# A change to a kernel

A Trainium2 kernel in Tile. Each change is traced through the code before it is run; then its result is given, and at the end why.

## The kernel

This version passes the check below. Parts that the changes do not touch are left out, as marked.

~~~python
import math
from contextlib import ExitStack
import concourse.bass as bass
import concourse.tile as tile
from concourse import mybir
from concourse.masks import make_identity
from concourse._compat import with_exitstack
F32 = mybir.dt.float32
F16 = mybir.dt.float16
BF16 = mybir.dt.bfloat16
AF = mybir.ActivationFunctionType
OP = mybir.AluOpType
AX = mybir.AxisListType
P = 128
QR = 32
NQR = P // QR
# ... lines 17 to 39 left out
):
    nc = tc.nc
    B, N, D = x.shape
    NT = N // P
    NE = e_l0.shape[1]
    NK = NE // P
    NQ = B // 2
    const = ctx.enter_context(tc.tile_pool(name="const", bufs=1))
# ... lines 48 to 50 left out
    work = ctx.enter_context(tc.tile_pool(name="work", bufs=4))
    bounce = ctx.enter_context(tc.tile_pool(name="bounce", bufs=4, space=bass.MemoryType.DRAM))
    def bank(name):
        return psum.tile([P, 512], F32, tag="bank", name=name)
    def tiles(ap):
        return ap.rearrange("p (t f) -> p t f", f=D)
    def blk(t):
        return slice(t * P, (t + 1) * P)
    def square_tile(name):
        return const.tile([P, NT, N], F32, tag="square", name=name, bufs=4)
# ... lines 61 to 68 left out
    adj_s = square_tile("adj_s")
# ... lines 70 to 72 left out
    xq, xt = [], []
# ... lines 74 to 77 left out
    for _ in range(NQ // 4):
# ... lines 79 to 90 left out
    def spread(w, n):
        return w[:, None, :].to_broadcast([P, n, D])
    load_x(0)
    load_x(1)
    w0 = const.tile([P, 2, D], F32, name="w0")
    nc.sync.dma_start(w0, w_l0.rearrange("o f g -> f o g"))
    ecol = const.tile([P, NK], F32, name="ecol")
    nc.sync.dma_start(ecol, e_l0.rearrange("o (k p) -> p (o k)", p=P))
    elast = const.tile([P, 1], F32, name="elast")
    nc.sync.dma_start(elast, bass.AP(tensor=e_l0.tensor, offset=e_l0.offset + NE - 1, ap=[[0, P], [1, 1]]))
# ... lines 101 to 107 left out
    th = load_rows(theta, "th")
    b1 = load_bcast(bias_l1, "b1")
# ... lines 110 to 112 left out
    phi1b = const.tile([P, 1], F32, name="phi1b")
# ... lines 114 to 117 left out
    last = ctx.enter_context(tc.tile_pool(name="last", bufs=1))
    prep_scope = ExitStack()
    prep = prep_scope.enter_context(tc.tile_pool(name="prep", bufs=1))
    by_source = tc.manual_schedule(engines={mybir.EngineType.PE, mybir.EngineType.DVE,
                                            mybir.EngineType.Activation, mybir.EngineType.Pool})
    by_source.__enter__()
    cols = prep.tile([P, N], F16, name="cols")
    nc.gpsimd.iota(cols, pattern=[[1, N]], base=0, channel_multiplier=0,
                   allow_small_or_imprecise_dtypes=True)
    rows = prep.tile([P, NT], F32, name="rows")
    nc.gpsimd.iota(rows, pattern=[[P, NT]], base=0, channel_multiplier=1,
# ... lines 129 to 136 stand in the diff
    minus_half = const.tile([P, NT, 2], F32, name="minus_half")
    nc.vector.memset(minus_half, -0.5)
    zero = const.tile([P, 1], F32, name="zero")
    nc.vector.memset(zero, 0.0)
    ones = const.tile([P, P], F32, name="ones")
    nc.vector.memset(ones, 1.0)
    upto = prep.tile([P, NT, N], F16, name="upto")
    for t in range(NT):
        nc.vector.tensor_scalar(upto[:, t, :], cols, rows[:, t : t + 1], None, OP.is_ge)
    shift, scale = {}, {}
    def ln_stats(q):
        for _ in stats_steps(q):
            pass
    def stats_steps(q, powers=False):
        st = stats.tile([P, NT, 2, 3], F32, tag="bn", name=f"bn_{q}", bufs=4)
        for k in range(NT):
            b, t = divmod(2 * k, NT)
            nc.vector.bn_stats(st[:, k].rearrange("p e s -> p (e s)"),
                               xt[q][:, b, t : t + 2, :].rearrange("p t f -> p f t"))
            yield
        sd = stats.tile([P, NT, 2], F32, tag="sd", name=f"sd_{q}", bufs=4)
        rs = stats.tile([P, NT, 2], F32, tag="rs", name=f"rs_{q}")
        sh = stats.tile([P, NT, 2], F32, tag="sh", name=f"sh_{q}")
        if powers:
            nc.gpsimd.tensor_scalar(sd, st[:, :, :, 2], 1.0 / D, EPS, OP.mult, OP.add)
            nc.gpsimd.tensor_tensor(rs, sd, minus_half, OP.pow)
            nc.gpsimd.tensor_mul(sh, st[:, :, :, 1], rs)
            nc.gpsimd.tensor_scalar(sh, sh, -1.0, None, OP.mult)
        else:
            nc.scalar.activation(sd, st[:, :, :, 2], AF.Sqrt, bias=eps, scale=1.0 / D)
            yield
# ... lines 168 to 173 left out
    def normed_tile(q):
        return work.tile([P, 2, NT, D], F32, tag="h", name=f"h_{q}", bufs=3)
# ... lines 176 to 182 left out
    def normed(q):
        h = normed_tile(q)
        for _ in normed_steps(q, h):
            pass
        return h
    def feature_major(name):
        return work.tile([P, NQR, 2, P], F32, tag="hT", name=name, bufs=4)
    def pe_steps(h, name, hT, copy=nc.scalar.copy):
        ps = [bank(f"p_{name}_{b}") for b in range(2)]
        for b in range(2):
            for t in range(NT):
                nc.tensor.transpose(ps[b][:, blk(t)], h[:, b, t, :], ident)
        yield
        for b, p in enumerate(ps):
            copy(hT[:, :, b, :].rearrange("p b (a c) -> p b a c", c=QR), crossed(p))
    def transposed(h, name):
        done = {}
        for _ in turn_steps(h, name, done):
            pass
        return done[name]
    def turn_steps(h, name, done):
        hb = late.tile([P, NQR, 2, NT, QR], F32, tag="hb", name=f"hb_{name}", bufs=2)
        for b in range(2):
            nc.vector.transpose(hb[:, :, b].rearrange("p j t r -> p t j r"),
                                h[:, b].rearrange("p t (j c) -> p t j c", c=QR))
            yield
        d = bounce.tile([NQR, QR, NQR, 2 * P], F32, tag="d", name=f"d_{name}")
        for i in range(NQR):
            nc.sync.dma_start(d[:, :, i, :].rearrange("j c e -> c j e"),
                              hb[i * QR : (i + 1) * QR].rearrange("c j b t r -> c j (b t r)"))
        hT = feature_major(name)
        nc.sync.dma_start(hT.rearrange("p i b n -> p (i b n)"), d.rearrange("j c i e -> (j c) (i e)"))
        done[name] = hT
    H = N // 2
    sums = {}
# ... lines 218 to 224 stand in the diff
                              (a21, OP.subtract, a11, a21), (s4, OP.subtract, a12, s2)):
            tc.keep_in_program_order(eng.tensor_tensor(out, p, q, op))
            yield
# ... lines 228 to 234 stand in the diff
                                             (a21, a21, 0, 0, True), (s4, s2, 2, 0, True)):
            for k in range(2):
                b = pt[bank_of + k][:, half * H : half * H + H]
                if out is s1:
                    nc.vector.tensor_add(out[:, k], b, p[:, k])
                elif first:
                    nc.vector.tensor_sub(out[:, k], b, p[:, k])
                else:
                    nc.vector.tensor_sub(out[:, k], p[:, k], b)
    def right_blocks(half, name, engs):
        right = {}
        for _ in right_steps(half, name, engs, right):
            pass
        return right
# ... lines 249 to 259 stand in the diff
            engs[i].tensor_sub(t[i], p, q)
            yield
    ORDER = ((1, "a", True), (6, "c", True), (5, "d", True), (7, "c", False), (2, "a", False),
             (4, "c", False), (3, "d", False))
    def products(name, form, left, right, evict):
        banks = {}
        for k, g, first in ORDER:
            if first:
                banks[g] = bank(f"p_{name}_{g}")
            form(banks[g], left[k], right[k], first)
            evict(k, banks[g])
            yield
    def by_feature(p, a, b, first):
        for k in range(2):
            nc.tensor.matmul(p[:, :H], b[:, k, :], a[:, k, :], start=(first and k == 0),
                             stop=(k == 1), skip_group_check=True)
    def by_token(p, a, b, first):
        for i in range(2):
            for k in range(2):
                nc.tensor.matmul(p[:, i * 2 * D : (i + 1) * 2 * D], a[:, k, blk(i)], b[:, k],
                                 start=(first and i == 0 and k == 0), stop=(k == 1),
# ... lines 281 to 287 stand in the diff
                nc.scalar.copy(m1[0], p)
            elif k == 6:
                nc.vector.tensor_add(m1[1], p, m1[0])
            elif k == 7:
                nc.vector.tensor_add(m1[2], p, m1[0])
            elif k == 5:
                return
            elif k == 2:
                nc.scalar.copy(dst[:, 0, :H], p)
            elif k == 4:
                nc.vector.tensor_add(dst[:, 0, H:], p, m1[0])
            elif k == 3:
                nc.vector.tensor_add(dst[:, 1, :H], p, m1[1])
        def evict2(k, p):
            evict(k, p)
            if k == 5:
                held.append(p)
            if k == 7:
                nc.vector.tensor_add(dst[:, 1, H:], held[0][:, :H], m1[2])
        held = []
        return products(name, by_feature, left, right, evict2)
    def at(hT, b):
        return lambda t: hT[:, t, b, :]
    def columns(xT):
        return lambda t: xT[:, blk(t)]
    def projected(name, *terms):
        p = bank(name)
        for t in range(NT):
            for i, (hT, w) in enumerate(terms):
                nc.tensor.matmul(p[:, blk(t)], hT(t), w, start=(i == 0),
                                 stop=(i == len(terms) - 1))
        return tiles(p)
    def quad_tile(name):
        return work.tile([P, 2, 2 * N + 2 * NT], F32, tag="quad", name=name, bufs=2)
    def bias(r):
        x11 = xq[r][:, :, 0, 0:2, :]
        nc.gpsimd.tensor_add(x11, x11, b0[:, None, None, :].to_broadcast([P, 2, 2, D]))
    g, rights = {}, {}
    def project_steps(q, hT, copy=nc.scalar.copy):
        r, w = divmod(q, 2)
        if w == 0:
            if r % 3 == 2:
                g[r] = square_tile(f"g_{r}").rearrange("p t (b w f) -> p t b w f", b=2, w=2)
            else:
                t = quad_tile(f"g_{r}").rearrange("p w e -> p (w e)")[:, : 4 * N]
                g[r] = t.rearrange("p (t b w f) -> p t b w f", t=NT, b=2, w=2)
        pg = [projected(f"p_g_{q}_{b}", (at(hT, b), w0[:, 1, :])) for b in range(2)]
        yield
        for b in range(2):
            copy(g[r][:, :, b, w, :], pg[b])
    def right_of(r):
        rights[r] = {}
        return right_steps(lambda J, b: g[r][:, 2 * J : 2 * J + 2, b], f"g_{r}", [nc.gpsimd] * 4, rights[r])
    def go(steps, n=99):
        for _ in range(n):
            if next(steps, steps) is steps:
                return
    def transpose_rows(banks, src, t):
# ... lines 346 to 361 stand in the diff
        nc.vector.tensor_scalar(m[:, t, :], adj_s[:, t, :], 0.0, None, OP.is_gt, OP.add,
                                accum_out=rc[:, t : t + 1])
    rch = prep.tile([P, NT], F16, name="rch")
    nc.vector.tensor_copy(rch, rc)
# ... lines 366 to 378 stand in the diff
            nc.tensor.matmul(pi[:, t : t + 1], upto[:, s, blk(t)], rch[:, s : s + 1],
                             start=(s == 0), stop=(s == t))
    pc = bank("p_count")
    for t in range(NT):
        nc.tensor.matmul(pc, rch[:, t : t + 1].to_broadcast([P, P]), upto[:, t, :],
                         start=(t == 0), stop=(t == NT - 1))
    incl = prep.tile([P, NT], F32, name="incl")
    nc.vector.tensor_copy(incl, pi[:, :NT])
    before = prep.tile([P, NT], F32, name="before")
# ... lines 388 to 401 stand in the diff
            nc.tensor.matmul(pg[kk], of_row[:, t, blk(kk)], m[:, t, :], start=(t == 0), stop=(t == NT - 1))
    for kk in range(NK):
# ... lines 404 to 410 stand in the diff
    at_col = prep.tile([P, NK, N], BF16, name="at_col")
    at_part = prep.tile([P, 3, NK, N], BF16, name="at_part")
    ecoln = prep.tile([P, NK], F32, name="ecoln")
    nc.gpsimd.tensor_scalar(ecoln, ecol, -1.0, None, OP.mult)
    parts = []
    for i in range(3):
        eh = prep.tile([P, NK], BF16, name=f"eh_{i}")
        nc.gpsimd.tensor_copy(eh, ecoln)
        part = prep.tile([P, NK], F32, name=f"part_{i}")
        nc.gpsimd.tensor_copy(part, eh)
        if i < 2:
# ... lines 422 to 434 stand in the diff
    for kk in range(NK):
        w = prep.tile([P, N], F32, tag="scan", name=f"scan_{kk}", bufs=1)
        nc.vector.tensor_tensor_scan(w, pg[kk], zero.to_broadcast([P, N]), bk[:, kk : kk + 1], OP.add, OP.add)
        s = prep.tile([P, N], F16, tag="scr", name=f"scr_c{kk}", bufs=2)
# ... lines 439 to 454 stand in the diff
    nc.tensor.transpose(p[:, blk(0)], qw, ident)
# ... lines 456 to 461 stand in the diff
        nc.vector.tensor_scalar(at_row[:, kk, :], cols, row_of[:, kk : kk + 1], None, OP.is_equal)
        nc.vector.tensor_scalar(at_col[:, kk, :], cols, col_of[:, kk : kk + 1], -1.0, OP.is_equal, OP.mult)
    for kk in range(NK):
        for i in range(3):
            nc.vector.tensor_scalar(at_part[:, i, kk, :], cols, col_of[:, kk : kk + 1],
                                    parts[i][:, kk : kk + 1], OP.is_equal, OP.mult)
    diag = prep.tile([P, NT, P], F32, name="diag")
    least = prep.tile([P, NT], F32, name="least")
    total = prep.tile([P, NT], F32, name="total")
    scores = {}
# ... lines 472 to 479 stand in the diff
                nc.tensor.matmul(pv, at_row[:, kk, blk(t)], at_part[:, i, kk, :], start=(kk == 0 and i == 0),
                                 stop=(kk == NK - 1 and i == 2))
# ... lines 482 to 493 stand in the diff
        own = split(att[:, t, :])[:, :, t, :]
        d = diag[:, t, :].rearrange("p (b c) -> p b c", c=QR)
        nc.gpsimd.tensor_mul(d, own, ident.rearrange("p (b c) -> p b c", c=QR))
        nc.gpsimd.tensor_sub(own, own, d)
    for t in range(NT):
        score_rows(t)
    next(turned[1])
    next(project[0])
    p_qk = bank("p_qk")
# ... lines 503 to 511 stand in the diff
    scaled_rows(NT - 1, us[-1])
    next(project[0], None)
    nc.scalar.copy(qk, p_qk[:, :D])
    pt = [bank(f"p_attT_{j}") for j in range(NT)]
    transpose_rows(pt, att, 0)
    next(project[1])
    transpose_rows(pt, att, 1)
    transpose_rows(pt, att, 2)
    transpose_rows(pt, att, 3)
    go(ln[2], NT + 1)
# ... lines 522 to 534 stand in the diff
    late = ctx.enter_context(tc.tile_pool(name="late", bufs=4))
# ... lines 536 to 542 stand in the diff
        else:
            nc.gpsimd.tensor_mul(split(s), src, split(scale))
        return s
    def loads(r):
        if r == NQ // 2 - 1:
            x_tile(last, 1)
# ... lines 549 to 558 stand in the diff
        go(normed_steps(q, h[q]))
    def turn(q):
        if q not in turning:
            turning[q] = turn_steps(h[q], f"hT0_{q}", hT)
# ... lines 563 to 590 stand in the diff
                nc.vector.tensor_add(u[1], pv, u[0])
            elif k == 5:
                held["d"] = pv
            elif k == 7:
                nc.vector.tensor_add(u[2], pv, u[0])
                nc.vector.tensor_add(u[2], held["d"], u[2])
            elif k == 2:
                diagonal(p, 0, 0, False)
                nc.vector.tensor_add(x_of(0, 0), of_pairs(pv), x_of(0, 0))
            elif k == 4:
                diagonal(p, 1, 0, False)
                nc.vector.tensor_add(x_of(1, 0), of_pairs(pv), x_of(1, 0))
            elif k == 3:
                diagonal(p, 0, 1, False)
                nc.vector.tensor_add(x_of(0, 1), of_pairs(pv), x_of(0, 1))
        def add(I, b, i):
            nc.gpsimd.tensor_add(x_of(I, b), x_of(I, b), of_pairs(u[i]))
        more = r + 1 < NQ // 2
        nothing = iter(())
        stats_a, stats_c = ahead.get(A + 5, nothing), ahead.get(C + 5, nothing)
        own_a, own_c = own.pop(A - 2, nothing), own.pop(C - 2, nothing)
# ... lines 612 to 645 stand in the diff
            if i == 0:
                if C + 2 < NQ:
                    go(turn(C + 2))
                if A + 4 < NQ:
                    normalise(A + 4)
                diagonal_of(r, 1)
                add(1, 0, 0)
            elif i == 1:
                add(0, 1, 1)
                if more:
                    go(projection(A + 2))
# ... lines 657 to 662 left out
            elif i == 3:
                add(1, 1, 2)
                if C + 4 < NQ:
                    normalise(C + 4)
                if r >= 3:
                    go(sums_ahead, 2)
            elif i == 4:
                if A + 4 < NQ:
                    go(turn(A + 4))
            elif i == 5:
                if more:
                    go(projection(C + 2))
                    go(right_of(r + 1))
                    diagonal_of(r + 1, 0)
                go(stats_c, NT + 1)
                go(own_c, NT)
            elif i == 6:
# ... lines 680 to 697 stand in the diff
        round0(NQ // 2 - 1)
# ... lines 699 to 729 stand in the diff
        if r not in values:
            values[r] = quad_tile(f"qkh_hv_{r}")
        return values[r][:, b]
    def layer2(q):
        h = normed(q)
        yield
        hT = transposed(h, f"hT2_{q}")
        yield
        yield
# ... lines 739 to 745 stand in the diff
        right = right_blocks(lambda J, b: feat[b][:, 2 * J : 2 * J + 2, :], f"feat_{q}", [nc.gpsimd] * 4)
# ... lines 747 to 754 stand in the diff
                xi = xt[q][:, b, i : i + 2, :]
                tc.keep_in_program_order(nc.gpsimd.tensor_add(xi, xi, spread(phi2b, 2)))
        yield
        h1T = msgT
        for b in range(2):
            ph = bank(f"p_phi1_{q}_{b}")
            nc.tensor.matmul(ph, phi1[:, 1, :], hT[:, :, b, :], start=True, stop=False)
            nc.tensor.matmul(ph, phi1[:, 0, :], msgT[:, b], start=False, stop=True)
            nc.scalar.activation(crossed(h1T[:, b]), split(ph), AF.Relu, bias=phi1b)
        yield
        for b in range(2):
            po = projected(f"p_l2_{q}_{b}", (columns(h1T[:, b]), phi2))
            nc.vector.tensor_add(xt[q][:, b], po, xt[q][:, b])
        ln_stats(q)
    def layer3(q):
        h = normed(q)
        yield
        hT = transposed(h, f"hT3_{q}")
        yield
        yield
        for b in range(2):
            pp = bank(f"p_qkh_{q}_{b}")
            nc.tensor.matmul(pp, qk, hT[:, :, b, :], start=True, stop=True)
            both = values_tile(q, b)
            qkh = both[:, :N]
            nc.vector.tensor_copy(crossed(qkh), split(pp))
            pv = projected(f"p_hv_{q}_{b}", (at(hT, b), vw))
            hv = both[:, N : N + NT * (D + 1)].rearrange("p (t f) -> p t f", f=D + 1)
            nc.vector.memset(hv[:, :, D : D + 1], 1.0)
            nc.vector.tensor_copy(hv[:, :, :D], pv)
            yield
            ex = square_tile(f"ex_{q}_{b}")
            for t in range(NT):
                ps = bank(f"p_score_{q}_{b}_{t}")
                nc.tensor.matmul(ps, hT[:, t, b, :], qkh, start=True, stop=True)
                nc.scalar.activation(ex[:, t, :], ps, AF.Tanh, scale=1.0 / (8.0 * math.sqrt(D)))
# ... lines 791 to 794 left out
            yield
            out_r = out[2 * q + b].rearrange("(t p) f -> p t f", p=P)
            rsum = stats.tile([P, NT], F32, tag="rsum", name=f"rsum_{q}_{b}", bufs=4)
            final = b == 1 and q == NQ - 1
            n = 1 if final else 2
            for i0 in range(0, NT, n):
                po = bank(f"p_av_{q}_{b}_{i0}").rearrange("p (i f) -> p i f", i=2)[:, :n]
                for i in range(n):
                    for t in range(NT):
                        nc.tensor.matmul(po[:, i, : D + 1], ex[:, t, blk(i0 + i)], hv[:, t, :],
                                         start=(t == 0), stop=(t == NT - 1))
                nc.vector.reciprocal(rsum[:, i0 : i0 + n], po[:, :, D])
                for i in range(n):
                    xi = xt[q][:, b, i0 + i, :]
                    nc.vector.scalar_tensor_tensor(xi, po[:, i, :D], rsum[:, i0 + i : i0 + i + 1], xi,
                                                   OP.mult, OP.add)
                if final:
                    nc.sync.dma_start(out_r[:, i0, :], xt[q][:, b, i0, :])
            if not final:
                nc.sync.dma_start(out_r, xt[q][:, b])
    adjTx = []
    def square():
        sq = square_tile("sq")
        load_crossed(sq, adj)
        adjTx.append(square_tile("adjTx"))
# ... lines 820 to 839 stand in the diff
    while waiting or active:
        if waiting:
            active += waiting.pop(0)
        if not waiting and len(active) == 2:
            active.reverse()
        active = [g for g in active if next(g, active) is not active]
_INS = [
    "x", "adj", "L0_gnn_W", "L0_gnn_e", "L0_gnn_bias", "L1_gnn_Theta1", "L1_gnn_bias",
    "L2_gnn_psi_w", "L2_gnn_psi_b", "L2_gnn_phi1_w", "L2_gnn_phi1_b", "L2_gnn_phi2_w",
    "L2_gnn_phi2_b", "L3_gnn_q", "L3_gnn_k", "L3_gnn_v",
]
_OUTS = [((32, 512, 128), "float32")]
def kernel(**inputs):
# ... lines 853 to 855 left out
    from concourse import mybir as _mybir
    from concourse.bass_utils import run_bass_kernel_spmd as _run
    nc = _bacc.Bacc("TRN2", target_bir_lowering=False, num_devices=1)
    arrays, args = {}, []
    for name in _INS:
        a = _np.ascontiguousarray(inputs[name])
        arrays[f"in_{name}_dram"] = a
        args.append(nc.dram_tensor(f"in_{name}_dram", a.shape, _mybir.dt.from_np(a.dtype), kind="ExternalInput").ap())
    for i, (shape, dtype) in enumerate(_OUTS):
        dt = _mybir.dt.from_np(_np.dtype(dtype))
        args.append(nc.dram_tensor(f"out_{i}_dram", shape, dt, kind="ExternalOutput").ap())
# ... lines 867 to 871 left out
~~~

## The check

Each version is built for the chip and then run in the instruction-level simulator with its race detector on. The run must end, and the outputs must be finite and agree with the reference within bounds. A version can fail by a data race, a semaphore race, a deadlock, NaN or inf, wrong values, a read of memory that it has not written, or a refusal by the build. The simulator fills memory that was never written with NaN and refuses most reads of bytes that still belong to an earlier tile. Tile gives a tile its slot at its first write; tiles of one tag take their slots in the order in which the code first writes them, while other ready work may be reordered; a deadlock over slots is found when the kernel is built. The race detector takes semaphore waits and drains, with what follows from them, as order. Queue order serves between TensorE's matmuls and transposes, except in the row-tile case below; on another engine it does not order a compute instruction's write after an earlier compute instruction's read, whatever the distance. It also counts as data races, when nothing orders them, two engines on one PSUM bank and 32-partition quadrant, reads included; two matmuls from different row tiles of one tiling mode into one bank and quadrant; and two Pool instructions in which different Q7 cores both read or both write the same 16 partitions, the cores being counted from each operand's start partition. A wait on an engine's compute instruction covers its earlier compute instructions. Most reads of SBUF or PSUM bytes last written under another tensor's name are refused, padding included.

## Change 1, to the kernel above

~~~diff
--- before.py
+++ after.py
@@ -129,8 +129,6 @@
                    allow_small_or_imprecise_dtypes=True)
     ident = const.tile([P, P], F32, name="ident")
     make_identity(nc, ident)
-    identh = prep.tile([P, P], BF16, name="identh")
-    nc.gpsimd.tensor_copy(identh, ident)
     eps = const.tile([P, 1], F32, name="eps")
     nc.vector.memset(eps, EPS)
     nc.scalar.activation(prep.tile([P, 1], F32, name="powers"), eps, AF.Exp)
@@ -218,7 +216,7 @@
     def sum_steps(mat, name, eng=nc.gpsimd):
         a11, a12 = mat[:, 0:2, 0:H], mat[:, 2:4, 0:H]
         a21, a22 = mat[:, 0:2, H:N], mat[:, 2:4, H:N]
-        extra = const.tile([P, 3, 2, H], F32, tag="sums", name=f"sums_{name}", bufs=3)
+        extra = const.tile([P, 3, 2, H], F32, tag="sums", name=f"sums_{name}", bufs=2)
         s1, s2, s4 = extra[:, 0], extra[:, 1], extra[:, 2]
         sums[name] = {1: a11, 2: a12, 3: s4, 4: a22, 5: s1, 6: s2, 7: a21}
         for out, op, p, q in ((s1, OP.add, a21, a22), (s2, OP.subtract, s1, a11),
@@ -228,7 +226,7 @@
     def att_sums():
         a11, a12 = attT[:, 0:2, 0:H], attT[:, 2:4, 0:H]
         a21, a22 = attT[:, 0:2, H:N], attT[:, 2:4, H:N]
-        extra = const.tile([P, 3, 2, H], F32, tag="sums", name="sums_att", bufs=3)
+        extra = const.tile([P, 3, 2, H], F32, tag="sums", name="sums_att", bufs=2)
         s1, s2, s4 = extra[:, 0], extra[:, 1], extra[:, 2]
         sums["att"] = {1: a11, 2: a12, 3: s4, 4: a22, 5: s1, 6: s2, 7: a21}
         for out, p, bank_of, half, first in ((s1, a21, 2, 1, False), (s2, s1, 0, 0, False),
@@ -249,11 +247,11 @@
     def right_steps(half, name, engs, right):
         b11, b12, b21, b22 = half(0, 0), half(0, 1), half(1, 0), half(1, 1)
         if len(b11.shape) == 4:
-            t = [work.tile([P, 2, 2, D], F32, tag="rt", name=f"rt_{name}_{i}", bufs=4) for i in range(4)]
+            t = [work.tile([P, 2, 2, D], F32, tag="rt", name=f"rt_{name}_{i}", bufs=6) for i in range(4)]
         else:
             t = []
             for i in range(2):
-                two = work.tile([P, 2, 2, D], F32, tag="rt", name=f"rt_{name}_{i}", bufs=4)
+                two = work.tile([P, 2, 2, D], F32, tag="rt", name=f"rt_{name}_{i}", bufs=6)
                 t += [two[:, 0], two[:, 1]]
         right.update({1: b11, 2: b21, 3: b22, 4: t[3], 5: t[0], 6: t[1], 7: t[2]})
         for i, (p, q) in enumerate(((b12, b11), (b22, t[0]), (b22, b12), (b21, t[1]))):
@@ -281,7 +279,8 @@
                                  skip_group_check=True)
     def u_tile(name):
         return work.tile([P, 2, H], F32, tag="u", name=f"u_{name}", bufs=3)
-    def mixed(name, left, right, dst, m1):
+    def mixed(name, left, right, dst):
+        m1 = dst[:, 0, H:], dst[:, 1, :H], dst[:, 1, H:]
         def evict(k, p):
             p = p[:, :H]
             if k == 1:
@@ -346,16 +345,6 @@
         for j in range(NT):
             nc.tensor.transpose(banks[j][:, blk(t)], src[:, t, blk(j)], ident)
     adjT = last.tile([P, NT, N], F32, tag="x", name="adjT")
-    cheb = square_tile("cheb")
-    def cheb_rows(i):
-        p = bank(f"p_cheb_{i}")
-        for t in range(NT):
-            if t == 2:
-                yield
-            nc.tensor.matmul(p, adjT[:, t, blk(i)], adj_s[:, t, :], start=(t == 0), stop=(t == NT - 1))
-        yield
-        nc.scalar.mul(cheb[:, i, :], p, 2.0)
-        nc.gpsimd.tensor_sub(cheb[:, i, blk(i)], cheb[:, i, blk(i)], ident)
     m = prep.tile([P, NT, N], BF16, name="m")
     rc = prep.tile([P, NT], F32, name="rc")
     for t in range(NT):
@@ -366,13 +355,6 @@
     att = square_tile("att")
     for t in range(NT):
         nc.gpsimd.tensor_scalar(att[:, t, :], m[:, t, :], -1.0, -NEG, OP.add, OP.mult)
-    pt = [bank(f"p_adjT_{j}") for j in range(NT)]
-    for t in range(NT):
-        transpose_rows(pt, adj_s, t)
-    for j in range(NT):
-        nc.scalar.copy(adjT[:, j, :], pt[j])
-    adjT_d = bounce.tile([N, N], F32, tag="adjT", name="adjT_d", bufs=1)
-    nc.sync.dma_start(adjT_d.rearrange("(t p) w -> p t w", p=P), adjT)
     pi = bank("p_incl")
     for t in range(NT):
         for s in range(t + 1):
@@ -388,14 +370,12 @@
     nc.vector.tensor_sub(before, incl, rc)
     befh = prep.tile([P, NT], BF16, name="befh")
     nc.vector.tensor_scalar(befh, before, float(NE), None, OP.min)
-    pieces = [cheb_rows(i) for i in range(NT)]
-    next(pieces[0])
     of_row = prep.tile([P, NT, NE], BF16, name="of_row")
     pb = bank("p_before")
     pg = [bank(f"p_row_{kk}") for kk in range(NK)]
     for t in range(NT):
-        s = prep.tile([P, NE], F16, tag="lt", name=f"lt_{t}", bufs=2)
-        nc.vector.tensor_scalar(s, cols[:, :NE], incl[:, t : t + 1], None, OP.is_lt)
+        s = prep.tile([P, NE], F16, tag="lt", name=f"lt_{t}", bufs=4)
+        nc.gpsimd.tensor_scalar(s, cols[:, :NE], incl[:, t : t + 1], None, OP.is_lt)
         nc.vector.scalar_tensor_tensor(of_row[:, t, :], cols[:, :NE], before[:, t : t + 1], s,
                                        OP.is_ge, OP.mult)
         for kk in range(NK):
@@ -404,7 +384,13 @@
         for t in range(NT):
             nc.tensor.matmul(pb[:, kk : kk + 1], of_row[:, t, blk(kk)], befh[:, t : t + 1],
                              start=(t == 0), stop=(t == NT - 1))
-    next(pieces[0])
+    pt = [bank(f"p_adjT_{j}") for j in range(NT)]
+    for t in range(NT):
+        transpose_rows(pt, adj_s, t)
+    for j in range(NT):
+        nc.scalar.copy(adjT[:, j, :], pt[j])
+    adjT_d = bounce.tile([N, N], F32, tag="adjT", name="adjT_d", bufs=1)
+    nc.sync.dma_start(adjT_d.rearrange("(t p) w -> p t w", p=P), adjT)
     row_of = prep.tile([P, NK], F32, name="row_of")
     col_of = prep.tile([P, NK], F32, name="col_of")
     at_row = prep.tile([P, NK, N], BF16, name="at_row")
@@ -422,13 +408,19 @@
             nc.gpsimd.tensor_sub(ecoln, ecoln, part)
         parts.append(part)
     elastn = prep.tile([P, 1], F32, name="elastn")
-    nc.vector.tensor_scalar(elastn, elast, -1.0, None, OP.mult)
+    nc.gpsimd.tensor_scalar(elastn, elast, -1.0, None, OP.mult)
+    us = [prep.tile([P, N], F32, tag="u", name=f"u_{t}", bufs=NT) for t in range(NT)]
+    def entries(t):
+        nc.scalar.mul(us[t], m[:, t, :], elastn)
+        nc.gpsimd.tensor_add(att[:, t, :], us[t], att[:, t, :])
+    entries(0)
     for kk in range(NK):
         s = prep.tile([P, N], F16, tag="scr", name=f"scr_r{kk}", bufs=2)
         nc.vector.tensor_scalar(s, pc, rows[:, kk : kk + 1], None, OP.is_le, OP.add,
                                 accum_out=row_of[:, kk : kk + 1])
     ln = [stats_steps(q, powers=q < 2) for q in range(4)]
     go(ln[0])
+    entries(1)
     go(ln[1])
     bk = prep.tile([P, NK], F32, name="bk")
     nc.vector.tensor_copy(bk, pb[:, :NK])
@@ -439,16 +431,12 @@
         nc.vector.tensor_scalar(s, w, rows[:, kk : kk + 1], None, OP.is_le, OP.add,
                                 accum_out=col_of[:, kk : kk + 1])
     h = {q: normed_tile(q) for q in range(3)}
-    hT = {q: feature_major(f"hT0_{q}") for q in range(3)}
+    hT = {q: feature_major(f"hT0_{q}") for q in range(4)}
     normal = [normed_steps(q, h[q]) for q in range(3)]
     copies = [nc.scalar.copy, nc.vector.tensor_copy, nc.scalar.copy]
     turned = [pe_steps(h[q], f"hT0_{q}", hT[q], copies[q]) for q in range(3)]
     project = [project_steps(q, hT[q], copies[q]) for q in range(3)]
-    next(pieces[0], None)
     go(normal[0])
-    next(pieces[1])
-    next(pieces[1])
-    next(pieces[1], None)
     next(turned[0])
     next(turned[0], None)
     p = bank("p_qk_t")
@@ -456,6 +444,9 @@
     nc.tensor.transpose(p[:, blk(1)], kw, ident)
     qkT = prep.tile([P, 2, D], F32, name="qkT")
     nc.scalar.copy(qkT, tiles(p)[:, :2, :])
+    go(normal[1], 4)
+    entries(2)
+    entries(3)
     go(normal[1])
     bias(0)
     for kk in range(NK):
@@ -472,8 +463,7 @@
     def score_rows(t):
         ph = bank(f"p_first_{t}")
         for kk in range(NK):
-            nc.tensor.matmul(ph, at_row[:, kk, blk(t)], at_col[:, kk, :], start=(kk == 0), stop=False)
-        nc.tensor.matmul(ph, identh, m[:, t, :], start=False, stop=True)
+            nc.tensor.matmul(ph, at_row[:, kk, blk(t)], at_col[:, kk, :], start=(kk == 0), stop=(kk == NK - 1))
         pv = bank(f"p_val_{t}")
         for kk in range(NK):
             for i in range(3):
@@ -482,12 +472,11 @@
         scores[t] = ph, pv
     def softmax_rows(t):
         ph, pv = scores[t]
-        u = prep.tile([P, N], F32, tag="u", name=f"u_{t}", bufs=NT)
+        u = us[t]
         nc.vector.scalar_tensor_tensor(u, ph, elastn, att[:, t, :], OP.mult, OP.add)
         nc.vector.tensor_tensor_reduce(u, pv, u, 1.0, 3.0e38, OP.add, OP.min, least[:, t : t + 1])
         nc.scalar.activation(u, u, AF.Exp, bias=least[:, t : t + 1], scale=-1.0,
                              accum_out=total[:, t : t + 1])
-        return u
     def scaled_rows(t, u):
         nc.vector.reciprocal(total[:, t : t + 1], total[:, t : t + 1])
         nc.scalar.mul(split(att[:, t, :]), crossed(u), total[:, t : t + 1])
@@ -503,9 +492,8 @@
     nc.tensor.matmul(p_qk[:, :D], qkT[:, 0, :], qkT[:, 1, :], start=True, stop=True)
     qk = const.tile([P, D], F32, name="qk")
     attT = square_tile("attT")
-    us = []
     for t in range(NT):
-        us.append(softmax_rows(t))
+        softmax_rows(t)
         if t > 0:
             scaled_rows(t - 1, us[t - 1])
     next(turned[1], None)
@@ -522,13 +510,8 @@
     next(project[1], None)
     go(ln[2])
     go(right_of(0))
-    adiag = const.tile([P, N], F32, name="adiag")
-    p = bank("p_adiag")
-    for t in range(NT):
-        nc.tensor.matmul(p[:, blk(t)], ones, diag[:, t, :], start=True, stop=True)
     for j in (0, 1, 2, 3):
         (nc.vector.tensor_copy if j == 1 else nc.scalar.copy)(attT[:, j, :], pt[j])
-    nc.scalar.copy(adiag, p)
     go(normal[2])
     att_sums()
     prep_scope.close()
@@ -536,7 +519,7 @@
     for _ in range(NQ // 4, NQ // 2 - 1):
         x_tile(late, NQ // 4 - 1)
     def straight(hT, b, scale, name):
-        s = late.tile([P, N], F32, tag="hs", name=name, bufs=4)
+        s = late.tile([P, N], F32, tag="hs", name=name, bufs=6)
         src = hT[:, :, b, :].rearrange("p b (a c) -> p a b c", c=QR)
         if scale is None:
             nc.gpsimd.tensor_copy(split(s), src)
@@ -549,10 +532,13 @@
         for b in range(4 * r, 4 * r + 4):
             tc.keep_in_program_order(load_x(b))
     def late_sums():
-        for name, mat in (("adj", adj_s), ("cheb", cheb)):
-            yield from sum_steps(mat, name)
+        yield from sum_steps(adj_s, "adj")
+        for out, op, p, q in ((1, OP.add, 1, 3), (2, OP.add, 2, 4), (0, OP.subtract, 0, 2)):
+            tc.keep_in_program_order(nc.gpsimd.tensor_tensor(th[:, out, :], th[:, p, :], th[:, q, :], op))
+            yield
+        tc.keep_in_program_order(nc.gpsimd.tensor_scalar(th[:, 2, :], th[:, 2, :], 2.0, None, OP.mult))
     ahead = {q: stats_steps(q) for q in range(4, NQ)}
-    own, turning, hd = {}, {}, {}
+    own, turning, hd, adiag = {}, {}, {}, []
     sums_ahead = late_sums()
     def normalise(q):
         h[q] = normed_tile(q)
@@ -563,28 +549,36 @@
         next(turning[q])
         return turning[q]
     def projection(q):
-        return project_steps(q, hT[f"hT0_{q}"] if q > 2 else hT[q])
+        return project_steps(q, hT[f"hT0_{q}"] if q > 3 else hT[q])
     def diagonal_of(r, b):
         for q in (2 * r, 2 * r + 1):
-            src = hT[f"hT0_{q}"] if q > 2 else hT[q]
-            hd[q, b] = straight(src, b, adiag, f"hd_{q}_{b}")
+            src = hT[f"hT0_{q}"] if q > 3 else hT[q]
+            hd[q, b] = straight(src, b, adiag[0], f"hd_{q}_{b}")
+    def x_block(r, I, b):
+        return xq[r][:, :, b, 2 * I : 2 * I + 2, :]
+    def of_pairs(ap):
+        return ap.rearrange("p i (w f) -> p w i f", w=2)
+    def halves(p):
+        return p.rearrange("p (i e) -> p i e", i=2)
+    def straight_block(p, src, I, weight, first):
+        for i in range(2):
+            for w in range(2):
+                nc.tensor.matmul(p[:, (2 * i + w) * D : (2 * i + w + 1) * D], src(w)[:, blk(2 * I + i)], weight,
+                                 start=(first and i == 0 and w == 0), stop=True, skip_group_check=True)
     def round0(r):
         now = rights.pop(r)
+        if r == 0:
+            adiag.append(work.tile([P, N], F32, tag="rt", name="adiag", bufs=6))
+            p_adiag = bank("p_adiag")
         A, C = 2 * r, 2 * r + 1
         def x_of(I, b):
-            return xq[r][:, :, b, 2 * I : 2 * I + 2, :]
-        def of_pairs(ap):
-            return ap.rearrange("p i (w f) -> p w i f", w=2)
+            return x_block(r, I, b)
         def diagonal(p, I, b, first):
-            for i in range(2):
-                for w in range(2):
-                    nc.tensor.matmul(p[:, (2 * i + w) * D : (2 * i + w + 1) * D], hd[A + w, b][:, blk(2 * I + i)],
-                                     w0[:, 0, :], start=(first and i == 0 and w == 0), stop=True,
-                                     skip_group_check=True)
+            straight_block(p, lambda w: hd[A + w, b], I, w0[:, 0, :], first)
         u = [u_tile(f"l0_{r}_{i}") for i in range(3)]
         held = {}
         def evict(k, p):
-            pv = p.rearrange("p (i e) -> p i e", i=2)
+            pv = halves(p)
             if k == 1:
                 nc.vector.tensor_add(tiles(u[0].rearrange("p i e -> p (i e)")), tiles(p), spread(b0, NT))
             elif k == 6:
@@ -612,34 +606,39 @@
         for i, _ in enumerate(products(f"l0_{r}", by_token, sums["att"], now, evict)):
             if r == 0:
                 if i == 0:
+                    pass
+                elif i == 1:
+                    for t in range(NT):
+                        nc.tensor.matmul(p_adiag[:, blk(t)], ones, diag[:, t, :], start=True, stop=True)
+                    nc.scalar.copy(adiag[0], p_adiag)
                     diagonal_of(0, 0)
                     diagonal_of(0, 1)
-                    next(turned[2])
-                elif i == 1:
                     add(1, 0, 0)
                     add(0, 1, 1)
+                    next(turned[2])
                     go(ln[3], NT + 1)
                     go(turned[2])
                     go(ln[3])
                     normalise(3)
                     go(ahead[4], NT)
-                    next(pieces[2])
                 elif i == 2:
-                    go(turn(3))
                     go(ahead[4])
-                    normalise(4)
+                    turned.append(pe_steps(h[3], "hT0_3", hT[3]))
                 elif i == 3:
                     add(1, 1, 2)
-                    go(projection(A + 2))
-                    next(pieces[2])
+                    go(projection(2))
+                    go(turned[3])
+                    normalise(4)
                     go(ahead[5], NT)
                 elif i == 4:
-                    go(pieces[2])
                     bias(1)
+                    go(turn(4))
                     go(ahead[5])
+                elif i == 5:
+                    go(projection(3))
+                    go(right_of(1))
+                    diagonal_of(1, 0)
                     normalise(5)
-                elif i == 5:
-                    go(turn(4))
                 elif i == 6:
                     go(stats_c, NT)
                 continue
@@ -680,18 +679,11 @@
                 go(stats_c)
         p = bank(f"p_l0_{r}_e")
         diagonal(p, 1, 1, True)
-        nc.vector.tensor_add(x_of(1, 1), of_pairs(p.rearrange("p (i e) -> p i e", i=2)), x_of(1, 1))
+        nc.vector.tensor_add(x_of(1, 1), of_pairs(halves(p)), x_of(1, 1))
         if r == 0:
-            next(pieces[3])
-            go(projection(C + 2))
-            go(right_of(1))
-            diagonal_of(1, 0)
-            go(pieces[3])
             go(stats_c)
         go(own_c)
         own[A], own[C] = stats_steps(A), stats_steps(C)
-        if r == 3:
-            nc.gpsimd.tensor_add(th12, th[:, 1:3, :], th[:, 3:5, :])
         if r + NQ // 4 < NQ // 2:
             loads(r + NQ // 4)
     def layer0_last():
@@ -699,31 +691,83 @@
         go(own[NQ - 2])
         go(own[NQ - 1])
         yield
-    def layer1(q):
-        h = normed(q)
-        yield
-        hT = transposed(h, f"hT1_{q}")
-        right = right_blocks(lambda J, b: h[:, b, 2 * J : 2 * J + 2, :], f"h_{q}", [nc.gpsimd] * 4)
-        yield
-        x12 = quad_tile(f"x12T_{q}")
-        x1T, x2T = (x12[:, i, : 2 * N].rearrange("p (b w) -> p b w", b=2) for i in range(2))
-        u = [u_tile(f"x12_{q}_{i}") for i in range(3)]
-        mixes = (mixed(f"x1T_{q}", sums["adj"], right, x1T, [t[:, 0] for t in u]),
-                 mixed(f"x2T_{q}", sums["cheb"], right, x2T, [t[:, 1] for t in u]))
-        for _ in zip(*mixes):
+    x1 = []
+    def layer1(r):
+        A, C = 2 * r, 2 * r + 1
+        h, hT, right, hs = {}, {}, {}, {}
+        def turned(q):
+            hT[q] = transposed(h[q], f"hT1_{q}")
+            right[q] = right_blocks(lambda J, b: h[q][:, b, 2 * J : 2 * J + 2, :], f"h_{q}", [nc.gpsimd] * 4)
+        def x1T(q):
+            if not x1:
+                x1.append(square_tile("x1T").rearrange("p (w b) e -> p w b e", w=2))
+            return x1[0][:, q % 2]
+        def first(q):
+            for _ in mixed(f"x1T_{q}", sums["adj"], right[q], x1T(q)):
+                pass
+            for b in range(2):
+                hs[q, b] = straight(hT[q], b, None, f"hs_{q}_{b}")
+        def weighed(q):
+            for b in range(2):
+                p = projected(f"p_w_{q}_{b}", (columns(hs[q, b]), th[:, 1, :]), (columns(x1T(q)[:, b]), th[:, 2, :]))
+                nc.scalar.copy(w1[:, :, b, q % 2, :], p)
+        h[A] = normed(A)
+        yield
+        turned(A)
+        h[C] = normed(C)
+        yield
+        first(A)
+        turned(C)
+        yield
+        first(C)
+        w1 = quad_tile(f"w_{r}").rearrange("p w e -> p (w e)")[:, : 4 * N]
+        w1 = w1.rearrange("p (t b w f) -> p t b w f", t=NT, b=2, w=2)
+        weighed(A)
+        yield
+        weighed(C)
+        right2 = right_blocks(lambda J, b: w1[:, 2 * J : 2 * J + 2, b], f"w_{r}", [nc.gpsimd] * 4)
+        yield
+        u = [u_tile(f"l1_{r}_{i}") for i in range(3)]
+        held = {}
+        def own(p, I, b, first):
+            straight_block(p, lambda w: hs[A + w, b], I, th[:, 0, :], first)
+        def done(p, y, I, b):
+            nc.vector.tensor_add(y, halves(p), y)
+            finish(y, I, b)
+        def finish(y, I, b):
+            x = x_block(r, I, b)
+            nc.vector.scalar_tensor_tensor(x, of_pairs(y), 0.0, x, OP.max, OP.add)
+        def evict(k, p):
+            if k == 1:
+                nc.vector.tensor_add(tiles(u[0].rearrange("p i e -> p (i e)")), tiles(p), spread(b1, NT))
+            elif k == 6:
+                nc.vector.tensor_add(u[1], halves(p), u[0])
+            elif k == 5:
+                held["d"] = halves(p)
+            elif k == 7:
+                nc.vector.tensor_add(u[2], halves(p), u[0])
+                nc.vector.tensor_add(u[2], held["d"], u[2])
+            elif k == 2:
+                own(p, 0, 0, False)
+                y = work.tile([P, NT, D], F32, tag="rt", name=f"y1_{r}", bufs=6)
+                nc.vector.tensor_add(y, tiles(p), spread(b1, NT))
+                finish(halves(y.rearrange("p t f -> p (t f)")), 0, 0)
+            elif k == 4:
+                own(p, 1, 0, False)
+                done(p, u[0], 1, 0)
+            elif k == 3:
+                own(p, 0, 1, False)
+                done(p, u[1], 0, 1)
+        for _ in products(f"l1_{r}", by_token, sums["adj"], right2, evict):
             pass
-        hs = [straight(hT, b, None, f"hs_{q}_{b}") for b in range(2)]
-        yield
-        for b in range(2):
-            po = projected(f"p_l1_{q}_{b}", (columns(hs[b]), th[:, 0, :]), (columns(x1T[:, b]), th12[:, 0, :]),
-                           (columns(x2T[:, b]), th12[:, 1, :]))
-            y = late.tile([P, NT, D], F32, tag="hs", name=f"y1_{q}_{b}", bufs=4)
-            nc.vector.tensor_add(y, po, spread(b1, NT))
-            nc.vector.scalar_tensor_tensor(xt[q][:, b], y, 0.0, xt[q][:, b], OP.max, OP.add)
-        if q == NQ - 1:
-            yield
-            yield
-        ln_stats(q)
+        p = bank(f"p_l1_{r}_e")
+        own(p, 1, 1, True)
+        done(p, u[2], 1, 1)
+        if C == NQ - 1:
+            yield
+            yield
+        ln_stats(A)
+        ln_stats(C)
     msgs, values = [], {}
     def values_tile(q, b):
         r = q + 2 * b
@@ -739,7 +783,7 @@
         feat = []
         for b in range(2):
             pf = projected(f"p_feat_{q}_{b}", (at(hT, b), psi))
-            feat.append(late.tile([P, NT, D], F32, tag="hs", name=f"feat_{q}_{b}", bufs=4))
+            feat.append(late.tile([P, NT, D], F32, tag="hs", name=f"feat_{q}_{b}", bufs=6))
             nc.vector.tensor_add(feat[b], pf, spread(psib, NT))
             nc.scalar.activation(feat[b], feat[b], AF.Relu)
         yield
@@ -747,8 +791,7 @@
         if q % 2 == 0:
             msgs.append(quad_tile(f"msgT_{q}"))
         msgT = msgs[-1][:, q % 2, : 2 * N].rearrange("p (b w) -> p b w", b=2)
-        u = [u_tile(f"msg_{q}_{i}") for i in range(2)]
-        for _ in mixed(f"msgT_{q}", sums["sq"], right, msgT, [u[0][:, 0], u[0][:, 1], u[1][:, 0]]):
+        for _ in mixed(f"msgT_{q}", sums["sq"], right, msgT):
             pass
         for b in range(2):
             for i in range(0, NT, 2):
@@ -820,20 +863,20 @@
         load_crossed(adjTx[0], adjT_d)
         yield
         for i in range(NT):
-            s = late.tile([P, N], F32, tag="hs", name=f"sq_{i}", bufs=4)
+            s = late.tile([P, N], F32, tag="hs", name=f"sq_{i}", bufs=6)
             nc.gpsimd.tensor_mul(split(s), crossed(sq[:, i, :]), crossed(sq[:, i, :]))
             nc.gpsimd.tensor_copy(sq[:, i, :], s)
         yield from sum_steps(sq, "sq")
-    th12 = const.tile([P, 2, D], F32, name="th12")
     for r in range(NQ // 2 - 1):
         round0(r)
     by_source.__exit__(None, None, None)
     next_layer = layer1(0)
     next(next_layer)
-    waiting = [[next_layer, layer0_last(), layer1(1)]]
-    waiting += [[layer1(q)] for q in range(2, NQ)]
+    waiting = [[next_layer, layer0_last()], [layer1(1)]]
+    for r in range(2, NQ // 2):
+        waiting += [[], [layer1(r)]]
     waiting[5].append(square())
-    waiting[-1].insert(0, layer2(0))
+    waiting[-1].append(layer2(0))
     waiting += [[layer2(q)] for q in range(1, NQ)]
     waiting += [[layer3(q)] for q in range(NQ)]
     active = []
~~~

### Trace

1. Inventory, in diff order.
   - `identh` goes.
   - Tag `sums` goes from 3 to 2 bufs (6 KiB each) and tag `rt` from 4 to 6 (2 KiB each).
   - `mixed` keeps its partial sums in `dst`.
   - `cheb`, its pieces and its square slot go.
   - The adjT transposes move after the `pg` matmuls. Tag `lt` gets 4 bufs and its compare moves to Pool.
   - `entries(t)` adds m·elastn to `att`; the `identh` matmul leaves `ph`.
   - `hT[3]` uses the PE route.
   - `adiag` becomes an `rt` tile, filled in round 0.
   - Tag `hs` goes to 6 bufs.
   - `th` is combined in place; `th12` goes.
   - `layer1` works on pairs: x1T is a square tile, w1 a quad tile, and a second Strassen product runs `by_token`.
   - The waiting list is rebuilt.

2. Algebra of layer 1. The old result is h·th0 + Ah·(th1+th3) + (2A²−I)h·(th2+th4). The new `th` steps give th1+=th3, th2+=th4, th0−=th2, then th2·=2. `weighed` forms h·th1 + Ah·th2, and the product applies A again, with `own` adding h·th0. The two agree. `sum_steps` yields 4 times and the `th` steps 3, so the doubling runs on the eighth `next`. Rounds 3 to 6 give `go(sums_ahead, 2)` four times, which makes 8. Complete.

3. Does in-place `mixed` clobber a partial? k=1 writes dst[0,H:], k=6 writes dst[1,:H] from it, and k=7 writes dst[1,H:] from it. Only then does k=4 overwrite dst[0,H:] and k=3 dst[1,:H]. k=2 writes the untouched dst[0,:H]. No loss.

4. Attention scores. Old: (m−at)·elastn + att. New: `entries` puts m·elastn into att, and ph = −at is multiplied by elastn. Equal. `us[t]` is written by ScalarE, read by Pool, then rewritten by VectorE under the same name, all of it tracked. `elastn` is made on Pool before `entries(0)`.

5. Banks around the moved transposes. `pc`, `pb`, `pg` and the four `pt` may exceed the pool if NK is large; the pool size and NK are left out. A PE wait there would be freed by VectorE's `row_of`, `bk` and scans, none of which needs `pt`. The `bn_stats` in between need only x. No cycle appears.

6. Tag `rt`, 6 slots. At round 0, i=5, adiag and four tiles of right_of(1) are wanted while all four old tiles have been read (only k=3 is left, and it uses b22). Fits. Before round 7, adiag + 4 + the first of h_0's two tiles make 6; the second waits for round 7's matmuls, which do not depend on it and may be scheduled first, `by_source` having ended. In steady state at iteration 3, layer1(0) takes 4 while layer1(1) holds 2, making 6. y1 comes after k=5, 6 and 7 have been consumed. Closed.

7. Tag `hs`, 6 slots. layer1(0) holds 4 until iteration 4, layer1(1) takes 2 at iteration 3, and layer2(0) takes 2 at iteration 16 beside layer1(7)'s 4. All are 6. Tag `quad`: w_7 with msgT_0 makes 2, and msgT_2 comes at iteration 19, after w_7. Tag `h`: at iteration 13 h13, h14 and layer2's make 3. Tag `square`: adj_s, x1T, sq and adjTx make 4, attT having gone after round 7. Tag `sums`: sq takes att's slot. All close in program order.

8. Space. Const loses 6+2+1 KiB, work gains 4, late gains 4. Net growth is negative.

9. `hT[3]`: `pe_steps` writes it at i=3 and `projection(3)` reads it at i=5. `q > 3` picks the dictionary names from 4 on, and `turn(4)` runs at i=4 before round 1's projection(4). Consistent.

10. `adiag` in round 0. Who owns the bytes read? `nc.tensor.matmul(p_adiag[:, blk(t)], ones, diag[:, t, :], ...)` reads `diag`, and `diag = prep.tile([P, NT, P], F32, name="diag")`. Before the change that matmul stood ahead of `prep_scope.close()`. It now runs inside `round0(0)`, after the close and after `late` was opened over the freed space. The printed writes to `late` tiles (hd, hb, x loads) come later in program order, so the data might still be intact. The tile is nevertheless used after its pool has ended, and no printed line extends its life. This stays open as a fault.

11. `finish` is new: `nc.vector.scalar_tensor_tensor(x, of_pairs(y), 0.0, x, OP.max, OP.add)`. `of_pairs(y)` has free dims w (step 128), i (step 256), f (step 1): three that do not merge. x merges to two. The Trainium skill's page on DVE scalar operands names the three-pattern 3-D form as tensor_tensor's and says it has no immediate. This instruction also needs a scalar and a second op. Instructions are 64 bytes, so three such patterns plus these fields may not fit. Earlier uses of this instruction had at most one or two dims after merging. The skill does not give this instruction's own layout, so a refusal is likely but not proved.

12. Pool compare for `lt`: inputs `cols` and `incl` are in SBUF, with no PSUM operand. `ph` ends with stop at kk=NK−1, and its start is unchanged. Both fine.

13. Weighing. Arithmetic and slot counts hold. Two places remain: `diag` used past the close of `prep`, and a three-dim pattern in `scalar_tensor_tensor`. Both would be met when the kernel is built, ahead of any value check. If the build lets the first through, a read of reassigned bytes is the next possibility. A refusal by the build is the forecast.

Verdict before the run: the build refuses it (chance of passing: 40 in 100).

### Result

The version was refused by the build.

~~~text
AssertionError: scalar_tensor_tensor: in0 lowers to [[512, 128], [128, 2], [256, 2], [1, 128]], which has 3 free dimensions of more than one element; the compiler back end takes at most two besides the partition dimension (contiguous dimensions merge: slice or rearrange the operand so that they do, or issue one scalar_tensor_tensor per outer index) (the compiler back end: "ScalarTensorTensor instruction requires 2D or 3D inputs")
  line 761, in layer1: for _ in products(f"l1_{r}", by_token, sums["adj"], right2, evict):
  line 268, in products: evict(k, banks[g])
  line 754, in evict: finish(halves(y.rearrange("p t f -> p (t f)")), 0, 0)
  line 739, in finish: nc.vector.scalar_tensor_tensor(x, of_pairs(y), 0.0, x, OP.max, OP.add)
~~~

## Trying a fix

Step 11 found this fault: the refused in0 is `of_pairs(y)`, whose free dimensions [128, 2], [256, 2], [1, 128] exceed the message's limit of two. Every `finish` call shares it, so a repair belongs there: one `scalar_tensor_tensor` per `w`, leaving only i and f.

~~~diff
--- before.py
+++ after.py
@@ -737,5 +737,6 @@
         def finish(y, I, b):
             x = x_block(r, I, b)
-            nc.vector.scalar_tensor_tensor(x, of_pairs(y), 0.0, x, OP.max, OP.add)
+            for w in range(2):
+                nc.vector.scalar_tensor_tensor(x[:, w], of_pairs(y)[:, w], 0.0, x[:, w], OP.max, OP.add)
         def evict(k, p):
             if k == 1:
~~~

With `w` fixed, in0 has [256, 2], [1, 128], and x likely merges to one run; both halves are covered once, so values stay and no tile is added. The risk is step 10's `diag`: printed `late` writes follow the `p_adiag` matmuls in program order, and overlapping first writes wait for last uses of earlier tiles, so it should hold. A slot deadlock among the left-out or reordered parts remains possible. Chance of passing: 77 in 100.

The patched version passed the check.

The pass confirms that both slices of `w` are legal operands and that no second fault which the check can see was hidden; the patched version was not run on a chip. The patch cures the fault. It gives up no part of the change: each `finish` call now issues two instructions where it issued one, four calls in a pair. "x likely merges to one run" leans on the left-out layout of `xq`. The worry about `diag` did not come true.

## Why change 1 failed

The deciding rule comes from the message: `scalar_tensor_tensor` takes at most two free dimensions of more than one element besides the partition, after contiguous ones merge.

Before the change, `layer1` worked on one `q` at a time. Its `y` was a whole [P, NT, D] tile in token order, so its free dimensions merged to one run. The pairing of A and C put `w` between block and feature and made the reordering necessary.

On a chip. The build refuses this version, so no program exists and nothing reaches a chip.

The trace in hindsight. The forecast was right, and step 11 decided it. Its reason was a guess, that the fields "may not fit" in 64 bytes; the message settles the limit itself.
Step 10 leaves `diag` "open as a fault". The patched version keeps that read after `prep_scope.close()` and passes. Tiles that overlap keep their first writes in program order, each waiting for the last use of the earlier tiles on its bytes, and the printed `late` writes come after the `p_adiag` matmuls.
Step 13 is false in "Both would be met when the kernel is built": only the `scalar_tensor_tensor` pattern was, and the patched version builds with the `diag` read.
Step 5 leans on left-out lines, the pool size and NK; the pass shows that no slot deadlock arises there.

To carry over. When a change gives `scalar_tensor_tensor` an operand with a new access pattern, by a rearrangement, a slice or a new layout, write out step and count of each free dimension, drop those of one element, merge what is contiguous, and see that at most two remain.
